# A change to a kernel

A Trainium2 kernel in raw Bass. Each change is traced through the code before it is run; then its result is given, and at the end why.

## The inputs

The reference program's inputs, by name, type and shape:

~~~text
x: float32 [32, 32, 256]
itok_B_1_198: int32 [32]
itok_B_0_7: int32 [32]
L0_cond_weights: float32 [200, 32, 32]
L0_ffn_ln1_w: float32 [256]
L0_ffn_ln2_w: float32 [256]
L0_ffn_wq: float32 [256, 2048]
L0_ffn_wk: float32 [256, 512]
L0_ffn_wv: float32 [256, 512]
L0_ffn_wo: float32 [2048, 256]
L0_ffn_gate_w: float32 [32, 256]
L0_ffn_bias_e: float32 [32]
L0_ffn_weg: float32 [32, 256, 128]
L0_ffn_weu: float32 [32, 256, 128]
L0_ffn_wed: float32 [32, 128, 256]
L0_ffn_wsg: float32 [256, 128]
L0_ffn_wsu: float32 [256, 128]
L0_ffn_wsd: float32 [128, 256]
L1_cond_weights: float32 [8, 32, 32]
L1_ffn_U: float32 [8, 256, 64]
L1_ffn_V: float32 [8, 64, 256]
L1_ffn_W1: float32 [256, 256]
L1_ffn_b1: float32 [256]
L1_ffn_W2: float32 [256, 8]
L1_ffn_b2: float32 [8]
~~~

## The kernel

This version passes the check below. Parts that the changes do not touch are left out, as marked.

~~~python
import numpy as np
import concourse.bass as bass
from concourse import mybir
from contextlib import ExitStack
B, S, H = 32, 32, 256
TOK = B * S
P = 128
NT = TOK // P
BT = P // S
HC = H // P
HQ, HKV, D = 16, 4, 128
GQ = HQ // HKV
NPAIR = HKV // 2
FR = D // 2
NC = 2
CT = NT // NC
CW = TOK // NC
E, K, I = 32, 4, 128
# ... lines 19 to 21 left out
MOE_TILES = TOK * K // P + E
# ... lines 23 to 35 left out
C_PART = C_ROW0 + E
C_PMOD = C_PART + 1
C_TOK = C_PMOD + 1
C_END = C_TOK + NT
# ... lines 40 to 56 left out
def build(nc, x, cond0, cond1, w_cond0, w_cond1, consts, ln1, ln2, wq, wk, wv, wo, gate, bias_e,
          weg, weu, wed, wsg, wsu, wsd, u_t, v_t, w1, b1, w2, b2, out):
    F32, BF16, I32, U32 = mybir.dt.float32, mybir.dt.bfloat16, mybir.dt.int32, mybir.dt.uint32
    ALU, ACT, AX = mybir.AluOpType, mybir.ActivationFunctionType, mybir.AxisListType.X
    ctx = ExitStack()
    with ctx:
        def sb(name, shape, dt=F32):
            return ctx.enter_context(nc.sbuf_tensor(name, shape, dt))
        def sem(name):
            return ctx.enter_context(nc.semaphore(name))
        cst = sb("cst", [P, C_END])
# ... lines 68 to 75 stand in the diff
        ss = sb("ss", [P, NT])
        rs = sb("rs", [P, 3, CT])
        gate_sb = sb("gate_sb", [P, HC, E])
        bias_sb = sb("bias_sb", [P, E])
# ... lines 80 to 92 left out
        rank = sb("rank", [P, NT, E])
# ... lines 94 to 112 left out
        arena = sb("arena", [P, sum(sizes.values())])
# ... lines 114 to 127 left out
        v_sb = part("v").rearrange("p (i n) -> p i n", i=CT)
        pr = part("pr").rearrange("p (n i s b k) -> p n i s b k", n=2, i=2, s=2, b=BT)
        prT = part("prT").rearrange("p (n i s q) -> p n i s q", n=2, i=2, s=2)
        oT = part("oT").rearrange("p (h t) -> p h t", h=HQ)
        GU = E * HC * 2 * I
        wgu_sb = arena[:, 0:GU].rearrange("p (e c m n) -> p e c m n", e=E, c=HC, m=2)
        wed_sb = arena[:, GU:GU + E * H].rearrange("p (e n) -> p e n", e=E)
        GU_EARLY = starts["q"] // (HC * 2 * I)
        assert GU + E * H <= starts["pr"]
# ... lines 137 to 143 stand in the diff
            assert free[0] <= at
            return arena[:, free[0] - n:free[0]]
        xg = late(XB * H).rearrange("p (n t) -> p n t", n=XB)
        xgT = late(2 * H).rearrange("p (n c t) -> p n c t", n=2, c=HC)
# ... lines 148 to 160 left out
        x_again = late(NT * H).rearrange("p (i t) -> p i t", i=NT)
        ut_sb = late(KR // P * H).rearrange("p (m n) -> p m n", n=H)
        vt_sb = late(HC * KR).rearrange("p (c n) -> p c n", c=HC)
        w1_sb = late(HC * H).rearrange("p (c n) -> p c n", c=HC)
        b1_sb = late(HC)
        w2_sb = late(HC * NSUB).rearrange("p (c n) -> p c n", c=HC)
        b2_sb = late(NSUB)
        xd = nc.dram_tensor("normed_tokens", (TOK, H), F32, kind="Internal").ap()
        token_map = nc.dram_tensor("token_map", (E * TOK, 1), I32, kind="Internal").ap()
        yd = nc.dram_tensor("expert_out", (MOE_TILES * P, H), F32, kind="Internal").ap()
        ps = ctx.enter_context(nc.psum_tensor("ps", [P, 8, 512], F32))
        ident = cst[:, C_IDENT:C_COS]
# ... lines 173 to 189 stand in the diff
        scores_filled = sem("scores_filled")
        scores_read = sem("scores_read")
        shifted = sem("shifted")
        exp_done = sem("exp_done")
        probs_ready = sem("probs_ready")
        probsT_filled = sem("probsT_filled")
        probsT_ready = sem("probsT_ready")
        pv_filled = sem("pv_filled")
        o_copied_act = sem("o_copied_act")
        o_copied_dve = sem("o_copied_dve")
        ld_router = sem("ld_router")
        ld_moe = sem("ld_moe")
        ld_again = sem("ld_again")
        ld_l1 = sem("ld_l1")
        x2s_ready = sem("x2s_ready")
        squares_done = sem("squares_done")
        logits_shifted = sem("logits_shifted")
        logits_exp = sem("logits_exp")
        chosen_ready = sem("chosen_ready")
        tri_ready = sem("tri_ready")
        shared_tanh = sem("shared_tanh")
# ... lines 211 to 243 left out
        vx_ready = sem("vx_ready")
        vxT_filled = sem("vxT_filled")
        vxT_ready = sem("vxT_ready")
        o_filled = sem("o_filled")
# ... lines 248 to 263 stand in the diff
        for job in jobs:
            who = "dve" if job[0] in DVE_JOBS else "act"
            count[who] += 1
            freed_by[job] = (dve_freed if who == "dve" else act_freed, count[who])
        def slot(job):
            n = place[job] % 2
            return ps[:, 2 * n:2 * n + 2, :]
        def wait_filled(eng, job):
# ... lines 272 to 278 stand in the diff
        def o_src(b):
            return ps[:, 4 + b, :].rearrange("p (i j q) -> p i j q", i=2, q=S)
# ... lines 281 to 292 stand in the diff
            sp.dma_start(wv_sb[:], wv).then_inc(ld_qkv, 16)
            sp.dma_start(wo_sb[:], wo).then_inc(ld_wo, 16)
            for dst, src in ((gate_sb[:], gate), (bias_sb[:], bias_e.broadcast_to([P, E])),
                             (ln2_sb[:], ln2.broadcast_to([P, H])), (wsg_sb[:], wsg), (wsu_sb[:], wsu), (wsd_sb[:], wsd)):
                sp.dma_start(dst, src).then_inc(ld_router, 16)
            sp.wait_ge(zeros_ready, 1)
            sp.dma_start(token_map.rearrange("(p a n) o -> p a (n o)", p=P, n=P),
                         zeros_i[:, None, :].broadcast_to([P, E * TOK // P // P, P])).then_inc(map_cleared, 16)
            x_rows = xd.rearrange("(i p) t -> p i t", p=P)
            sp.wait_ge(x2s_ready, 1)
            sp.dma_start(x_rows[:, 0:CT, :], xs[:, 0:CT, :]).then_inc(xn_stored, 16)
            sp.wait_ge(rope_done, len(ropes))
            for e0, e1 in ((0, GU_EARLY), (GU_EARLY, E)):
                if e0:
                    sp.wait_ge(scores_filled, 2 * len(units))
                for m, w in enumerate((weg, weu)):
                    sp.dma_start(wgu_sb[:, e0:e1, :, m, :], w[:, e0:e1]).then_inc(ld_moe, 16)
            sp.wait_ge(pv_filled, 2 * len(units))
            sp.dma_start(wed_sb, wed).then_inc(ld_moe, 16)
            sp.wait_ge(x2s_ready, 2)
            sp.dma_start(x_rows[:, CT:NT, :], xs[:, CT:NT, :]).then_inc(xn_stored, 16)
            sp.wait_ge(*freed_by["wo", 1])
            sp.dma_start(x_again, x.rearrange("(i b) c t -> (b c) i t", b=BT)).then_inc(ld_again, 16)
            for dst, src in ((ut_sb, u_t), (vt_sb, v_t), (w1_sb, w1), (b1_sb, b1), (w2_sb, w2),
                             (b2_sb, b2.broadcast_to([P, NSUB]))):
                sp.dma_start(dst, src).then_inc(ld_l1, 16)
            def store_y(n, k):
                sp.wait_ge(y_copied, n + 1)
                sp.dma_start(yd[bass.ds(n * P, P), :], ye[:, k, :]).then_inc(y_stored[k], 16)
            with sp.Fori(0, MOE_TILES // XB) as g:
                for k in range(XB):
                    store_y(g * XB + k, k)
            o_t = out.rearrange("(i b) c t -> i (b c) t", b=BT)
            for i in range(NT):
                sp.wait_ge(final_ready, i + 1)
                sp.dma_start(o_t[i], h_sb[:, i, :]).then_inc(stored, 16)
# ... lines 329 to 340 stand in the diff
                u = units.index((c, g))
                pool.wait_ge(rope_prod, n + 1)
                if u >= 2:
                    pool.wait_ge(scores_filled, 2 * (u - 1))
                a = rope_c[:, n % 2].rearrange("p e (b s) -> p e b s", s=S)
                b = rope_s[:, n % 2].rearrange("p e (b s) -> p e b s", s=S)
                if kind == "k":
                    for s in range(2):
                        lanes = slice(FR * s, FR * s + FR)
# ... lines 350 to 357 left out
            for c in range(NC):
                pool.wait_ge(rows_ready, c + 1)
                for i in range(c * CT, (c + 1) * CT):
                    for k in range(K):
                        pool.indirect_dma_start(out=token_map, out_offset=bass.IndirectOffsetOnAxis(ap=row_i[:, i, k:k + 1], axis=0),
                                                in_=tok_i[:, i:i + 1], in_offset=None).then_inc(scattered, 16)
            pool.wait_ge(blocks_ready, 1)
            pool.wait_ge(scattered, 16 * NT * K)
            pool.indirect_dma_start(out=tile_tok_i[0:MOE_TILES, :], out_offset=None,
                                    in_=token_map.rearrange("(a n) o -> a (n o)", n=P),
                                    in_offset=bass.IndirectOffsetOnAxis(ap=block_i[0:MOE_TILES, :], axis=0)).then_inc(map_gathered, 16)
            pool.wait_ge(tables_ready, 1)
            pool.wait_ge(xn_stored, 32)
            for n in range(MOE_TILES):
                if n >= XB:
                    pool.wait_ge(x_filled, n - XB + 1)
                pool.indirect_dma_start(out=xg[:, n % XB, :], out_offset=None, in_=xd,
                                        in_offset=bass.IndirectOffsetOnAxis(ap=src_i[:, n:n + 1], axis=0)
# ... lines 376 to 378 left out
            for i in range(NT):
                if i >= 2:
                    pool.wait_ge(combined, i - 1)
                for k in range(K):
                    pool.indirect_dma_start(out=yg[:, i % 2, k, :], out_offset=None, in_=yd,
                                            in_offset=bass.IndirectOffsetOnAxis(ap=slot_i[:, i, k:k + 1], axis=0)
# ... lines 385 to 401 stand in the diff
                last.then_inc(act_freed, 1)
            def copy_v(c):
                for n in range(CT // 2):
                    wait_filled(act, ("v", c, n))
                    nc.scalar.activation(v_sb[:, 2 * n:2 * n + 2, :], slot(("v", c, n)), ACT.Copy).then_inc(act_freed, 1)
# ... lines 407 to 410 left out
            def copy_probsT(u):
                for s in range(2):
                    act.wait_ge(probsT_filled, 2 * u + s + 1)
                    nc.scalar.activation(prT[:, s], ps[:, 6 + s, :].rearrange("p (i k t) -> p i k t", i=2, k=2),
                                         ACT.Copy).then_inc(probsT_ready, 1)
            def copy_o(u):
                c, g = units[u]
                for n in range(2):
                    act.wait_ge(pv_filled, 2 * u + n + 1)
# ... lines 420 to 425 stand in the diff
            copy_o(0)
            exps(1)
            copy_probsT(1)
# ... lines 429 to 431 left out
            def squares(c):
                act.wait_ge(dve_freed, freed_by["wo", c][1])
                for i in range(c * CT, (c + 1) * CT):
                    last = nc.scalar.activation(xs[:, i, :], h_sb[:, i, :], ACT.Square, accum_out=ss[:, i:i + 1])
                last.then_inc(squares_done, 1)
            def router(c):
                wait_filled(act, ("x2T", c))
                nc.scalar.activation(xT[:, :, c * CW:(c + 1) * CW], slot(("x2T", c)), ACT.Copy).then_inc(act_freed, 1)
# ... lines 440 to 442 left out
                wait_filled(act, ("shared_gu", c))
                if c:
                    act.wait_ge(ring_filled, place["shared_y", c - 1] + 1)
                nc.scalar.activation(sh[:], slot(("shared_gu", c))[:, 0, :], ACT.Tanh, scale=0.5).then_inc(shared_tanh, 1)
# ... lines 447 to 455 left out
            def copy_x(n, k, first):
# ... lines 457 to 459 left out
                nc.scalar.activation(xgT[:, k % 2], ps[:, k % 2, 0:H].rearrange("p (c t) -> p c t", c=HC),
                                     ACT.Copy).then_inc(x_copied, 1)
            def tanh(n, k, first):
# ... lines 463 to 465 left out
                nc.scalar.activation(th[:, k % 2], ps[:, 2 + k % 2, 0:I], ACT.Tanh, scale=0.5).then_inc(tanh_done, 1)
            def copy_y(n, k, first):
# ... lines 468 to 470 left out
                nc.scalar.activation(ye[:, k, :], ps[:, 6 + k % 2, 0:H], ACT.Copy).then_inc(y_copied, 1)
# ... lines 472 to 498 left out
            for i in range(NT):
                act.wait_ge(z_filled, i + 1)
                nc.scalar.activation(zT[:, i % 2], ps[:, 0, 0:H].rearrange("p (c t) -> p c t", c=HC), ACT.Copy).then_inc(z_copied, 1)
                if i:
                    act.wait_ge(vxT_filled, i)
                    nc.scalar.activation(vxT[:, (i - 1) % 2], ps[:, 5, :].rearrange("p (m t) -> p m t", t=P),
                                         ACT.Copy).then_inc(vxT_ready, 1)
# ... lines 506 to 510 left out
                nc.scalar.activation(al[:, i % 2, 1], al[:, i % 2, 0], ACT.Exp, accum_out=al[:, i % 2, 3, 1:2]).then_inc(alpha_exp, 1)
            act.wait_ge(vxT_filled, NT)
            nc.scalar.activation(vxT[:, (NT - 1) % 2], ps[:, 5, :].rearrange("p (m t) -> p m t", t=P), ACT.Copy).then_inc(vxT_ready, 1)
        @block.vector
        def _(dve):
            step = [0]
            def link(ins):
                step[0] += 1
                ins.then_inc(dve_step, 1)
                dve.wait_ge(dve_step, step[0])
            def rsqrt_mean(c, v, y, t):
                link(nc.vector.tensor_scalar(v, ss[:, c * CT:(c + 1) * CT], 1.0 / H, EPS, ALU.mult, ALU.add))
                link(nc.vector.tensor_scalar(y.bitcast(I32), v.bitcast(I32), -0.5, RSQRT_SEED, ALU.mult, ALU.add))
                for _ in range(3):
# ... lines 525 to 549 stand in the diff
                if n >= 2:
                    dve.wait_ge(rope_done, n - 1)
                y = slot(job).rearrange("p e (b s) -> p e b s", s=S)
                shape = [P, 2, CW // S, S]
                nc.vector.tensor_tensor(rope_c[:, n % 2].rearrange("p e (b s) -> p e b s", s=S), y,
                                        cosT[:, None, None, :].broadcast_to(shape), ALU.mult)
                ins = nc.vector.tensor_tensor(rope_s[:, n % 2].rearrange("p e (b s) -> p e b s", s=S), y[:, ::-1],
                                              sinT[:, :, None, :].broadcast_to(shape), ALU.mult)
                ins.then_inc(dve_freed, 1)
                dve.wait_ge(dve_freed, freed_by[job][1])
# ... lines 560 to 570 left out
            def softmax_norm(u):
                for n in range(2):
# ... lines 573 to 575 left out
                    nc.vector.tensor_tensor(rows_of(n), rows_of(n), st[:, n, 2, :, None].broadcast_to([P, CT * BT, S]),
                                            ALU.mult).then_inc(probs_ready, 1)
            def copy_o(u):
                c, g = units[u]
                for n in range(2):
                    dve.wait_ge(pv_filled, 2 * u + n + 1)
                    for b in range(2, BT):
                        last = nc.vector.tensor_copy(o_dst(g, n, b), o_src(b))
                    last.then_inc(o_copied_dve, 1)
            def residual(c):
                wait_filled(dve, ("wo", c))
                hc = h_sb[:, c * CT:(c + 1) * CT, :]
# ... lines 588 to 594 stand in the diff
                rsqrt_mean(c, v, y, t)
                for i in range(CT):
                    n = c * CT + i
                    last = nc.vector.scalar_tensor_tensor(out=xs[:, n, :], in0=h_sb[:, n, :], scalar=y[:, i:i + 1],
                                                          in1=ln2_sb[:], op0=ALU.mult, op1=ALU.mult)
                last.then_inc(x2s_ready, 1)
            def router_shift(c):
                wait_filled(dve, ("logits", c))
                y = slot(("logits", c))[:, 0, 0:CT * E].rearrange("p (i e) -> p i e", e=E)
# ... lines 604 to 606 left out
                ins.then_inc(dve_freed, 1)
                dve.wait_ge(dve_freed, freed_by["logits", c][1])
                dve.sem_inc(logits_shifted, 1)
            def router_choose(c):
# ... lines 611 to 628 left out
                with nc.allow_low_precision(reason="sums of flags are 0 or 1"):
                    nc.vector.tensor_reduce(chosen[:, tiles, :], picked[:, tiles].rearrange("p i k e -> p i e k"),
                                            AX, ALU.add).then_inc(chosen_ready, 1)
# ... lines 632 to 639 left out
            def shared_hidden(c):
# ... lines 641 to 643 left out
                nc.vector.scalar_tensor_tensor(out=sh[:], in0=sh[:], scalar=0.5, in1=y[:, 1, :],
                                               op0=ALU.mult, op1=ALU.mult).then_inc(dve_freed, 1)
            def rows(c):
                tiles = slice(c * CT, (c + 1) * CT)
                wait_filled(dve, ("rank", c))
                y = slot(("rank", c))[:, 0, 0:CT * E].rearrange("p (i e) -> p i e", e=E)
                link(nc.vector.tensor_copy(rank[:, tiles, :], y))
                link(nc.vector.tensor_tensor(row_of[:, tiles, :], rank[:, tiles, :],
                                             cst[:, None, C_ROW0:C_PART].broadcast_to([P, CT, E]), ALU.add))
                link(nc.vector.tensor_tensor(tmp_ke[:], picked[:, tiles], row_of[:, tiles, None, :].broadcast_to([P, CT, K, E]), ALU.mult))
                link(nc.vector.tensor_reduce(row_f[:, tiles, :], tmp_ke[:], AX, ALU.add))
                nc.vector.tensor_copy(row_i[:, tiles, :], row_f[:, tiles, :]).then_inc(rows_ready, 1)
                if c == 0:
                    dve.sem_inc(dve_freed, 1)
            def tile_tables():
                n_e, c_e, cum, first, done, t = (tab[:, m] for m in range(6))
                link(nc.vector.tensor_copy(n_e, slot(("rank", 1))[:, 1, 0:E]))
                dve.sem_inc(dve_freed, 1)
# ... lines 662 to 667 left out
                tile, mine, before, block = (col[:, m:m + 1] for m in range(4))
# ... lines 669 to 674 left out
                nc.vector.scalar_tensor_tensor(out=block_i[:], in0=mine, scalar=float(TOK // P), in1=block,
                                               op0=ALU.mult, op1=ALU.add).then_inc(blocks_ready, 1)
# ... lines 677 to 687 left out
                wait_filled(dve, ("table", 0))
                y = slot(("table", 0))[:, 0, :]
                link(nc.vector.tensor_copy(expert_of[:], y[0:1, M:2 * M]))
                nc.vector.tensor_copy(src_i[:], y[:, 0:M]).then_inc(dve_freed, 1)
                dve.wait_ge(dve_freed, freed_by["table", 0][1])
                dve.sem_inc(tables_ready, 1)
            def shared_add(c):
                wait_filled(dve, ("shared_y", c))
                hc = h_sb[:, c * CT:(c + 1) * CT, :]
                ins = nc.vector.tensor_tensor(hc, slot(("shared_y", c)).rearrange("p b (i t) -> p (b i) t", t=H), hc, ALU.add)
                ins.then_inc(dve_freed, 1)
                dve.wait_ge(dve_freed, freed_by["shared_y", c][1])
                if c == 0:
                    dve.wait_ge(ld_again, 16)
                link(nc.vector.tensor_tensor(hc, hc, x_again[:, c * CT:(c + 1) * CT, :], ALU.add))
            nc.vector.memset(ones[:], 1.0)
            nc.vector.memset(zeros_i[:], 0).then_inc(zeros_ready, 1)
            nc.vector.tensor_copy(tok_i[:], cst[:, C_TOK:C_END]).then_inc(tok_ready, 1)
            nc.vector.tensor_copy(tri[:], cst[:, C_TRI:C_IOTA]).then_inc(tri_ready, 1)
            for job in qk_jobs(0, 0):
                rope(job)
            softmax_shift(0)
            for n, job in enumerate(qk_jobs(0, 1)):
                rope(job)
# ... lines 712 to 722 left out
            for n, job in enumerate(qk_jobs(1, 1)):
                rope(job)
# ... lines 725 to 727 left out
                    second_norm(0)
            copy_o(2)
            softmax_shift(3)
            router_shift(0)
# ... lines 732 to 742 stand in the diff
            rows(1)
            tile_tables()
            shared_add(1)
            def hidden(n, k, first):
                dve.wait_ge(tanh_done, n + 1)
                g, u = ps[:, 2 + k % 2, 0:I], ps[:, 2 + k % 2, I:2 * I]
                nc.vector.scalar_tensor_tensor(out=ga[:, k % 2], in0=th[:, k % 2], scalar=1.0, in1=g,
                                               op0=ALU.add, op1=ALU.mult).then_inc(ga_made, 1)
                dve.wait_ge(ga_made, n + 1)
                if not first:
                    dve.wait_ge(h_filled, n - 1)
                nc.vector.tensor_tensor(hm[:, k % 2], ga[:, k % 2], u, ALU.mult).then_inc(h_made, 1)
            def copy_h(n, k, first):
# ... lines 756 to 758 left out
                nc.vector.tensor_copy(hmT[:, k % 2], ps[:, 4 + k % 2, 0:P]).then_inc(h_copied, 1)
# ... lines 760 to 783 left out
            def finish(i):
                dve.wait_ge(o_filled, i + 1)
                nc.vector.tensor_tensor(h_sb[:, i, :], ps[:, 6 + i % 2, 0:H], h_sb[:, i, :], ALU.add).then_inc(final_ready, 1)
            combine(0)
            for i in range(NT):
# ... lines 789 to 801 left out
                nc.vector.tensor_tensor(vx[:, i % 2].rearrange("p (k r) -> p k r", r=R),
                                        ps[:, 2 + i % 2, :].rearrange("p (k r) -> p k r", r=R),
                                        a[:, 2, :, None].broadcast_to([P, NSUB, R]), ALU.mult).then_inc(vx_ready, 1)
                if i:
                    finish(i - 1)
            finish(NT - 1)
        @block.tensor
        def _(pe):
            def claim(job):
# ... lines 811 to 835 stand in the diff
                            w = wk_sb[:, hc, g, e, :] if job[0] == "k" else wq_sb[:, hc, g, job[3], e, :]
# ... lines 837 to 842 stand in the diff
                    for n in range(2):
                        i = c * CT + 2 * job[2] + n
                        for hc in range(HC):
                            last = nc.tensor.matmul(slot(job)[:, n, :], xT[:, hc, i * P:(i + 1) * P], wv_sb[:, hc, :],
                                                    start=(hc == 0), stop=(hc == HC - 1))
                    last.then_inc(ring_filled, 1)
            def scores(u):
                pe.wait_ge(rope_done, (u + 1) * (GQ + 1))
                if u:
                    pe.wait_ge(o_copied_act, 2 * u)
                for n in range(2):
                    bank = ps[:, 4 + n, :].rearrange("p (i s b k) -> p i b s k", i=2, s=2, b=BT)
                    for i in range(2):
                        for b in range(BT):
                            blk = (2 * n + i) * BT + b
                            for e in range(2):
                                last = nc.tensor.matmul(bank[:, i, b], q_sb[:, u % 2, e, blk].rearrange("p j q -> p (j q)"),
# ... lines 860 to 867 stand in the diff
                        pe.wait_ge(o_copied_dve, 2 * u)
                    for i in range(2):
                        for s in range(2):
# ... lines 871 to 892 stand in the diff
                pe.wait_ge(o_copied_dve, 4 * (c + 1))
                if c == 0:
                    pe.wait_ge(ld_wo, 16)
                y = slot(("wo", c)).rearrange("p b (i t) -> p (b i) t", t=H)
                for i in range(CT):
                    for h in range(HQ):
# ... lines 899 to 919 stand in the diff
                for i in range(CT):
                    for hc in range(HC):
                        last = nc.tensor.transpose(slot(("x2T", c))[:, hc, i * P:(i + 1) * P],
                                                   xs[:, c * CT + i, hc * P:(hc + 1) * P], ident)
                last.then_inc(ring_filled, 1)
            def router(c):
                pe.wait_ge(act_freed, freed_by["x2T", c][1])
# ... lines 927 to 932 left out
                        last = nc.tensor.matmul(slot(("logits", c))[:, 0, i * E:(i + 1) * E], xT[:, hc, n * P:(n + 1) * P],
                                                gate_sb[:, hc, :], start=(hc == 0), stop=(hc == HC - 1))
# ... lines 935 to 938 left out
                        last = nc.tensor.matmul(slot(("shared_gu", c))[:, m, :], w[:, hc, :], xT[:, hc, c * CW:(c + 1) * CW],
                                                start=(hc == 0), stop=(hc == HC - 1))
                last.then_inc(ring_filled, 1)
            def ranks(c):
                claim(("rank", c))
                pe.wait_ge(chosen_ready, c + 1)
                if c == 0:
                    pe.wait_ge(tri_ready, 1)
                for i in range(CT):
                    n = c * CT + i
                    y = slot(("rank", c))[:, 0, i * E:(i + 1) * E]
                    last = nc.tensor.matmul(y, tri[:], chosen[:, n, :], start=True, stop=(n == 0))
                    for m in range(n):
                        last = nc.tensor.matmul(y, ones[:], chosen[:, m, :], start=False, stop=(m == n - 1))
                if c == NC - 1:
                    for m in range(NT):
                        last = nc.tensor.matmul(slot(("rank", c))[:, 1, 0:E], ones[:], chosen[:, m, :],
                                                start=(m == 0), stop=(m == NT - 1))
                last.then_inc(ring_filled, 1)
            def shared_out(c):
                claim(("shared_y", c))
                pe.wait_ge(*freed_by["shared_gu", c])
                y = slot(("shared_y", c)).rearrange("p b (i t) -> p (b i) t", t=H)
# ... lines 962 to 973 stand in the diff
            claim(("table", 0))
            pe.wait_ge(tile_tok_ready, 1)
            M = MOE_TILES
            nc.tensor.transpose(slot(("table", 0))[:, 0, 0:M], tile_tok[0:M], ident[0:M, 0:M])
            nc.tensor.transpose(slot(("table", 0))[0:1, 0, M:2 * M], col[0:M, 1:2], ident[0:M, 0:M]).then_inc(ring_filled, 1)
            shared_out(1)
            pe.wait_ge(ld_moe, 16 * 5)
            pe.wait_ge(*freed_by["shared_y", 1])
# ... lines 982 to 1003 left out
            def transpose_h(n, k, first):
# ... lines 1005 to 1007 left out
                nc.tensor.transpose(ps[:, 4 + k % 2, 0:P], hm[:, k % 2], ident).then_inc(h_filled, 1)
            def down(n, k, first):
# ... lines 1010 to 1013 left out
                nc.tensor.matmul(ps[:, 6 + k % 2, 0:H], hmT[:, k % 2], w, start=True, stop=True).then_inc(y_filled, 1)
# ... lines 1015 to 1048 left out
            gate_up(n, 3, False)
            transpose_h(n - 1, 2, False)
            down(n - 2, 1, False)
            transpose_h(n, 3, False)
            down(n - 1, 2, False)
            down(n, 3, False)
            pe.wait_ge(ld_l1, 16 * 6)
            pe.wait_ge(y_copied, MOE_TILES)
            def transpose_vx(i):
                pe.wait_ge(vx_ready, i + 1)
                for m in range(KR // P):
                    last = nc.tensor.transpose(ps[:, 5, m * P:(m + 1) * P], vx[:, i % 2, m * P:(m + 1) * P], ident)
                last.then_inc(vxT_filled, 1)
            def low_rank_out(i):
# ... lines 1063 to 1065 left out
                for m in range(KR // P):
                    last = nc.tensor.matmul(ps[:, 6 + i % 2, 0:H], vxT[:, i % 2, m, :], ut_sb[:, m, :],
# ... lines 1068 to 1104 left out
def layout(a):
    def g(name):
        return np.asarray(a[name])
    def feat(w, n):
        return w.reshape(HC, P, n).transpose(1, 0, 2)
# ... lines 1110 to 1117 stand in the diff
        "wv": feat(g("L0_ffn_wv"), HKV * D),
        "wo": g("L0_ffn_wo").reshape(HQ, D, H).transpose(1, 0, 2),
        "gate": feat(g("L0_ffn_gate_w").T, E), "bias_e": g("L0_ffn_bias_e").reshape(1, E),
        "weg": g("L0_ffn_weg").reshape(E, HC, P, I).transpose(2, 0, 1, 3),
        "weu": g("L0_ffn_weu").reshape(E, HC, P, I).transpose(2, 0, 1, 3),
        "wed": g("L0_ffn_wed").transpose(1, 0, 2),
        "wsg": feat(g("L0_ffn_wsg"), I), "wsu": feat(g("L0_ffn_wsu"), I), "wsd": g("L0_ffn_wsd"),
        "u_t": g("L1_ffn_U").transpose(0, 2, 1).reshape(KR // P, P, H).transpose(1, 0, 2),
# ... lines 1126 to 1140 left out
~~~

## The check

Each version is built for the chip and then run in the instruction-level simulator with its race detector on. The run must end, and the outputs must be finite and agree with the reference within bounds. A version can fail by a data race, a semaphore race, a deadlock, NaN or inf, wrong values, a read of memory that it has not written, or a refusal by the build. The simulator fills memory that was never written with NaN and refuses most reads of bytes that still belong to an earlier tile. The race detector takes semaphore waits and drains, with what follows from them, as order. Queue order serves between TensorE's matmuls and transposes, except in the row-tile case below; on another engine it does not order a compute instruction's write after an earlier compute instruction's read, whatever the distance. It also counts as data races, when nothing orders them, two engines on one PSUM bank and 32-partition quadrant, reads included; two matmuls from different row tiles of one tiling mode into one bank and quadrant; and two Pool instructions in which different Q7 cores both read or both write the same 16 partitions, the cores being counted from each operand's start partition. A wait on an engine's compute instruction covers its earlier compute instructions. Most reads of SBUF or PSUM bytes last written under another tensor's name are refused, padding included.

## Change 1, to the kernel above

~~~diff
--- before.py
+++ after.py
@@ -68,8 +68,7 @@
         h_sb = sb("h_sb", [P, NT, H])
         xs = sb("xs", [P, NT, H])
         xT = sb("xT", [P, HC, TOK])
-        cond_sb = sb("cond_sb", [P, 2, NT], I32)
-        cidx = sb("cidx", [P, 2, NT], I32)
+        subj = sb("subj", [B, 2], I32)
         wbd = sb("wbd", [P, 2, NT, P])
         ln1_sb = sb("ln1_sb", [P, HC])
         ln2_sb = sb("ln2_sb", [P, H])
@@ -137,7 +136,7 @@
         st = sb("st", [P, 2, 3, CT * BT])
         XB = 4
         x_first = arena[:, starts["oT"]:starts["oT"] + NT * H].rearrange("p (i t) -> p i t", i=NT)
-        wst = arena[:, starts["oT"] + NT * H:starts["oT"] + NT * (H + 2 * S)].rearrange("p (m i s) -> p m i s", m=2, s=S)
+        mix = arena[0:B, starts["oT"] + NT * H:starts["oT"] + NT * H + 2 * S * S].rearrange("b (m n) -> b m n", m=2)
         free = [starts["pr"]]
         def late(n):
             free[0] += n
@@ -173,17 +172,18 @@
         cosT = cst[:, C_COS:C_SIN]
         sinT = cst[:, C_SIN:C_MASK].rearrange("p (e s) -> p e s", e=2)
         mask = cst[:, C_MASK:C_TRI]
+        ld_subj = sem("ld_subj")
         ld_first = sem("ld_first")
+        ld_x = sem("ld_x")
         ld_qkv = sem("ld_qkv")
         ld_wo = sem("ld_wo")
-        cidx_ready = sem("cidx_ready")
-        wst_loaded = [sem(f"wst_loaded{m}") for m in range(2)]
-        wbd_ready = sem("wbd_ready")
+        mix_gathered = [sem(f"mix_gathered{m}") for m in range(2)]
+        wbd_zeroed = sem("wbd_zeroed")
+        wbd_ready = [sem(f"wbd_ready{m}") for m in range(2)]
         ring_filled = sem("ring_filled")
         act_freed = sem("act_freed")
         dve_freed = sem("dve_freed")
         dve_step = sem("dve_step")
-        xs_ready = sem("xs_ready")
         k_zeroed = sem("k_zeroed")
         rope_prod = sem("rope_prod")
         rope_done = sem("rope_done")
@@ -248,16 +248,15 @@
         final_ready = sem("final_ready")
         stored = sem("stored")
         units = [(c, g) for c in range(NC) for g in range(NPAIR)]
-        DVE_JOBS = ("k", "q", "wo", "logits", "shared_gu", "rank", "table", "shared_y")
-        jobs = [("cond", c) for c in range(NC)] + [("xT", c) for c in range(NC)]
+        DVE_JOBS = ("cond", "k", "q", "wo", "logits", "shared_gu", "rank", "table", "shared_y")
+        jobs = [("cond", 0), ("cond", 1), ("xT", 0)]
         def qk_jobs(c, g):
             return [("k", c, g)] + [("q", c, g, j) for j in range(GQ)]
         def v_jobs(c):
             return [("v", c, n) for n in range(CT // 2)]
-        jobs += qk_jobs(0, 0) + v_jobs(0) + qk_jobs(0, 1) + qk_jobs(1, 0) + v_jobs(1)
-        jobs += [("wo", 0)] + qk_jobs(1, 1) + [("x2T", 0), ("logits", 0), ("shared_gu", 0), ("wo", 1)]
-        jobs += [("rank", 0), ("shared_y", 0), ("x2T", 1), ("logits", 1), ("shared_gu", 1), ("rank", 1)]
-        jobs += [("table", 0), ("shared_y", 1)]
+        jobs += qk_jobs(0, 0) + [("xT", 1)] + v_jobs(0) + qk_jobs(0, 1) + qk_jobs(1, 0) + v_jobs(1)
+        jobs += [("wo", 0)] + qk_jobs(1, 1) + [("x2T", 0), ("logits", 0), ("shared_gu", 0), ("rank", 0), ("shared_y", 0)]
+        jobs += [("wo", 1), ("x2T", 1), ("logits", 1), ("shared_gu", 1), ("rank", 1), ("table", 0), ("shared_y", 1)]
         place = {job: n for n, job in enumerate(jobs)}
         freed_by = {}
         count = {"act": 0, "dve": 0}
@@ -272,7 +271,6 @@
             eng.wait_ge(ring_filled, place[job] + 1)
         ropes = [job for job in jobs if job[0] in ("k", "q")]
         rope_no = {job: n for n, job in enumerate(ropes)}
-        N_FIRST = 3 + 2 * BT
         def o_dst(g, n, b):
             heads = oT[:, 2 * g * GQ:2 * (g + 1) * GQ, :]
             return heads.rearrange("p j (n i b q) -> p n b i j q", n=2, b=BT, q=S)[:, n, b]
@@ -281,12 +279,10 @@
         block = ctx.enter_context(nc.Block())
         @block.sync
         def _(sp):
+            sp.dma_start(subj[:, 0:1], cond0).then_inc(ld_subj, 16)
+            sp.dma_start(subj[:, 1:2], cond1).then_inc(ld_subj, 16)
+            sp.dma_start(x_first, x.rearrange("(i b) c t -> (b c) i t", b=BT)).then_inc(ld_x, 16)
             sp.dma_start(cst[:], consts).then_inc(ld_first, 16)
-            for m, cond in enumerate((cond0, cond1)):
-                for q in range(BT):
-                    sp.dma_start(cond_sb[S * q:S * q + S, m, :],
-                                 cond[q:q + 1, :].broadcast_to([S, NT])).then_inc(ld_first, 16)
-            sp.dma_start(x_first, x.rearrange("(i b) c t -> (b c) i t", b=BT)).then_inc(ld_first, 16)
             sp.dma_start(ln1_sb[:], ln1).then_inc(ld_first, 16)
             sp.dma_start(wk_sb[:], wk).then_inc(ld_qkv, 16)
             sp.dma_start(wq_sb[:], wq).then_inc(ld_qkv, 16)
@@ -329,12 +325,11 @@
             sp.wait_ge(stored, 16 * NT)
         @block.gpsimd
         def _(pool):
-            pool.wait_ge(cidx_ready, 1)
+            pool.wait_ge(ld_subj, 32)
             for m, w in enumerate((w_cond0, w_cond1)):
-                for i in range(NT):
-                    pool.indirect_dma_start(out=wst[:, m, i, :], out_offset=None, in_=w,
-                                            in_offset=bass.IndirectOffsetOnAxis(ap=cidx[:, m, i:i + 1], axis=0)
-                                            ).then_inc(wst_loaded[m], 16)
+                pool.indirect_dma_start(out=mix[:, m, :], out_offset=None, in_=w,
+                                        in_offset=bass.IndirectOffsetOnAxis(ap=subj[:, m:m + 1], axis=0)
+                                        ).then_inc(mix_gathered[m], 16)
             pool.wait_ge(k_zeroed, 1)
             for n, job in enumerate(ropes):
                 kind, c, g = job[:3]
@@ -385,17 +380,23 @@
                                             ).then_inc(picked_up[i % 2], 16)
         @block.scalar
         def _(act):
+            act.wait_ge(wbd_zeroed, 1)
+            for m in range(2):
+                act.wait_ge(mix_gathered[m], 16)
+                for q in range(BT):
+                    act.dma_start(wbd[S * q:S * q + S, m, :, S * q:S * q + S],
+                                  mix[q:B:BT, m, :].rearrange("i (c d) -> c i d", c=S)).then_inc(wbd_ready[m], 16)
             for c in range(NC):
                 wait_filled(act, ("cond", c))
                 y = slot(("cond", c)).rearrange("p b (i t) -> p (b i) t", t=H)
                 for i in range(CT):
-                    nc.scalar.activation(xs[:, c * CT + i, :], y[:, i, :], ACT.Square,
-                                         accum_out=ss[:, c * CT + i:c * CT + i + 1])
-                nc.scalar.activation(h_sb[:, c * CT:(c + 1) * CT, :], y, ACT.Copy).then_inc(act_freed, 1)
-            for c in range(NC):
+                    last = nc.scalar.activation(xs[:, c * CT + i, :], y[:, i, :], ACT.Square,
+                                                accum_out=ss[:, c * CT + i:c * CT + i + 1])
+                last.then_inc(squares_done, 1)
+            def copy_xT(c):
                 wait_filled(act, ("xT", c))
                 if c == 0:
-                    act.wait_ge(ld_first, 16 * N_FIRST)
+                    act.wait_ge(ld_first, 32)
                 for hc in range(HC):
                     last = nc.scalar.activation(xT[:, hc, c * CW:(c + 1) * CW], slot(("xT", c))[:, hc, :], ACT.Copy,
                                                 scale=ln1_sb[:, hc:hc + 1])
@@ -420,6 +421,8 @@
                     for b in range(2):
                         last = nc.scalar.activation(o_dst(g, n, b), o_src(b), ACT.Copy)
                     last.then_inc(o_copied_act, 1)
+            copy_xT(0)
+            copy_xT(1)
             copy_v(0)
             exps(0)
             copy_probsT(0)
@@ -525,25 +528,18 @@
                     link(nc.vector.scalar_tensor_tensor(out=t, in0=y, scalar=-0.5, in1=y, op0=ALU.mult, op1=ALU.mult))
                     link(nc.vector.tensor_tensor(t, t, v, ALU.mult))
                     link(nc.vector.scalar_tensor_tensor(out=y, in0=t, scalar=1.5, in1=y, op0=ALU.add, op1=ALU.mult))
-            nc.vector.memset(wbd[:], 0.0)
+            nc.vector.memset(wbd[:], 0.0).then_inc(wbd_zeroed, 1)
             nc.vector.memset(k_sb[:], 0.0).then_inc(k_zeroed, 1)
-            dve.wait_ge(ld_first, 16 * N_FIRST)
-            nc.vector.tensor_scalar(cidx[:], cond_sb[:], float(S), cst[:, C_PMOD:C_PMOD + 1],
-                                    ALU.mult, ALU.add).then_inc(cidx_ready, 1)
-            for m in range(2):
-                dve.wait_ge(wst_loaded[m], 16 * NT)
-                for q in range(BT):
-                    last = nc.vector.tensor_copy(wbd[S * q:S * q + S, m, :, S * q:S * q + S], wst[S * q:S * q + S, m])
-                last.then_inc(wbd_ready, 1)
-                if m == 0:
-                    for c in range(NC):
-                        dve.wait_ge(act_freed, freed_by["cond", c][1])
-                        v, y, t = rs[:, 0], rs[:, 1], rs[:, 2]
-                        rsqrt_mean(c, v, y, t)
-                        for i in range(CT):
-                            n = c * CT + i
-                            last = nc.vector.tensor_scalar(xs[:, n, :], h_sb[:, n, :], y[:, i:i + 1], None, ALU.mult)
-                        last.then_inc(xs_ready, 1)
+            for c in range(NC):
+                wait_filled(dve, ("cond", c))
+                nc.vector.tensor_copy(h_sb[:, c * CT:(c + 1) * CT, :], slot(("cond", c)).rearrange("p b (i t) -> p (b i) t", t=H))
+                v, y, t = rs[:, 0], rs[:, 1], rs[:, 2]
+                dve.wait_ge(squares_done, c + 1)
+                rsqrt_mean(c, v, y, t)
+                for i in range(CT):
+                    n = c * CT + i
+                    last = nc.vector.tensor_scalar(xs[:, n, :], h_sb[:, n, :], y[:, i:i + 1], None, ALU.mult)
+                last.then_inc(dve_freed, 1)
             def rope(job):
                 n = rope_no[job]
                 wait_filled(dve, job)
@@ -588,7 +584,7 @@
                 y = slot(("wo", c)).rearrange("p b (i t) -> p (b i) t", t=H)
                 nc.vector.tensor_tensor(hc, y, hc, ALU.add).then_inc(dve_freed, 1)
             def second_norm(c):
-                dve.wait_ge(squares_done, c + 1)
+                dve.wait_ge(squares_done, NC + c + 1)
                 if c == 0:
                     dve.wait_ge(ld_router, 16 * 6)
                 v, y, t = rs[:, 0], rs[:, 1], rs[:, 2]
@@ -732,11 +728,11 @@
             softmax_norm(3)
             shared_hidden(0)
             router_choose(0)
+            rows(0)
             copy_o(3)
+            shared_add(0)
             residual(1)
             second_norm(1)
-            rows(0)
-            shared_add(0)
             router_shift(1)
             router_choose(1)
             shared_hidden(1)
@@ -811,25 +807,29 @@
                 n = place[job]
                 if n >= 2:
                     pe.wait_ge(*freed_by[jobs[n - 2]])
-            pe.wait_ge(wbd_ready, 1)
-            pe.wait_ge(ld_first, 16 * N_FIRST)
+            pe.wait_ge(wbd_ready[0], 16 * BT)
+            pe.wait_ge(ld_x, 16)
             for c in range(NC):
                 claim(("cond", c))
                 y = slot(("cond", c)).rearrange("p b (i t) -> p (b i) t", t=H)
                 for i in range(CT):
                     last = nc.tensor.matmul(y[:, i, :], wbd[:, 0, c * CT + i, :], x_first[:, c * CT + i, :], start=True, stop=True)
                 last.then_inc(ring_filled, 1)
-            for c in range(NC):
+            def transpose_first(c):
                 claim(("xT", c))
-                pe.wait_ge(xs_ready, c + 1)
+                if c == 0:
+                    pe.wait_ge(ld_first, 32)
+                pe.wait_ge(*freed_by["cond", c])
                 for i in range(CT):
                     for hc in range(HC):
                         last = nc.tensor.transpose(slot(("xT", c))[:, hc, i * P:(i + 1) * P],
                                                    xs[:, c * CT + i, hc * P:(hc + 1) * P], ident)
                 last.then_inc(ring_filled, 1)
-            def project_qk(c, g):
+            def project_qk(c, g, before=None):
                 pe.wait_ge(act_freed, freed_by["xT", c][1])
-                for job in qk_jobs(c, g):
+                for n, job in enumerate(qk_jobs(c, g)):
+                    if n == GQ and before is not None:
+                        transpose_probs(before)
                     claim(job)
                     for e in range(2):
                         for hc in range(HC):
@@ -837,6 +837,9 @@
                             last = nc.tensor.matmul(slot(job)[:, e, :], w, xT[:, hc, c * CW:(c + 1) * CW],
                                                     start=(hc == 0), stop=(hc == HC - 1))
                     last.then_inc(ring_filled, 1)
+                if before is not None:
+                    attend(before, 0)
+                    attend(before, 1)
             def project_v(c):
                 for job in v_jobs(c):
                     claim(job)
@@ -860,8 +863,7 @@
                                                         k_sb[:, u % 2, e, blk].rearrange("p s k -> p (s k)"),
                                                         start=(e == 0), stop=(e == 1))
                     last.then_inc(scores_filled, 1)
-            def attend(u):
-                c, g = units[u]
+            def transpose_probs(u):
                 for n in range(2):
                     pe.wait_ge(probs_ready, 2 * u + n + 1)
                     if u and n == 0:
@@ -871,22 +873,23 @@
                             last = nc.tensor.transpose(ps[:, 6 + n, (2 * i + s) * P:(2 * i + s + 1) * P],
                                                        pr[:, n, i, s].rearrange("p b k -> p (b k)"), ident)
                     last.then_inc(probsT_filled, 1)
-                for n in range(2):
-                    if n == 0:
-                        pe.wait_ge(probsT_ready, 2 * u + 2)
-                        pe.wait_ge(act_freed, freed_by["v", c, CT // 2 - 1][1])
-                    else:
-                        pe.wait_ge(o_copied_act, 2 * u + 1)
-                        pe.wait_ge(o_copied_dve, 2 * u + 1)
-                    for i in range(2):
-                        for s in range(2):
-                            kv = 2 * g + s
-                            for b in range(BT):
-                                rows = slice(S * b, S * b + S)
-                                last = nc.tensor.matmul(ps[:, 4 + b, (2 * i + s) * P:(2 * i + s + 1) * P],
-                                                        v_sb[rows, 2 * n + i, kv * D:(kv + 1) * D],
-                                                        prT[rows, n, i, s, :], start=True, stop=True)
-                    last.then_inc(pv_filled, 1)
+            def attend(u, n):
+                c, g = units[u]
+                if n == 0:
+                    pe.wait_ge(probsT_ready, 2 * u + 2)
+                    pe.wait_ge(act_freed, freed_by["v", c, CT // 2 - 1][1])
+                else:
+                    pe.wait_ge(o_copied_act, 2 * u + 1)
+                    pe.wait_ge(o_copied_dve, 2 * u + 1)
+                for i in range(2):
+                    for s in range(2):
+                        kv = 2 * g + s
+                        for b in range(BT):
+                            rows = slice(S * b, S * b + S)
+                            last = nc.tensor.matmul(ps[:, 4 + b, (2 * i + s) * P:(2 * i + s + 1) * P],
+                                                    v_sb[rows, 2 * n + i, kv * D:(kv + 1) * D],
+                                                    prT[rows, n, i, s, :], start=True, stop=True)
+                last.then_inc(pv_filled, 1)
             def project_o(c):
                 claim(("wo", c))
                 pe.wait_ge(o_copied_act, 4 * (c + 1))
@@ -899,21 +902,6 @@
                         last = nc.tensor.matmul(y[:, i, :], oT[:, h, i * P:(i + 1) * P], wo_sb[:, h, :],
                                                 start=(h == 0), stop=(h == HQ - 1))
                 last.then_inc(ring_filled, 1)
-            pe.wait_ge(ld_qkv, 48)
-            project_qk(0, 0)
-            project_v(0)
-            scores(0)
-            project_qk(0, 1)
-            attend(0)
-            scores(1)
-            project_qk(1, 0)
-            project_v(1)
-            attend(1)
-            scores(2)
-            project_o(0)
-            project_qk(1, 1)
-            attend(2)
-            scores(3)
             def transpose_second(c):
                 claim(("x2T", c))
                 pe.wait_ge(x2s_ready, c + 1)
@@ -962,12 +950,28 @@
                 for i in range(CT):
                     last = nc.tensor.matmul(y[:, i, :], sh[:, i * P:(i + 1) * P], wsd_sb[:], start=True, stop=True)
                 last.then_inc(ring_filled, 1)
+            transpose_first(0)
+            pe.wait_ge(ld_qkv, 48)
+            project_qk(0, 0)
+            transpose_first(1)
+            project_v(0)
+            scores(0)
+            project_qk(0, 1, before=0)
+            scores(1)
+            project_qk(1, 0, before=1)
+            project_v(1)
+            scores(2)
+            project_o(0)
+            project_qk(1, 1, before=2)
+            scores(3)
             transpose_second(0)
             router(0)
-            attend(3)
+            transpose_probs(3)
+            ranks(0)
+            attend(3, 0)
+            shared_out(0)
+            attend(3, 1)
             project_o(1)
-            ranks(0)
-            shared_out(0)
             transpose_second(1)
             router(1)
             ranks(1)
@@ -1110,8 +1114,8 @@
     wq = g("L0_ffn_wq").reshape(HC, P, NPAIR, 2, GQ, FR, 2).transpose(1, 0, 2, 4, 6, 3, 5)
     wk = g("L0_ffn_wk").reshape(HC, P, NPAIR, 2, FR, 2).transpose(1, 0, 2, 5, 3, 4)
     return {
-        "x": g("x"), "cond0": g("itok_B_1_198").reshape(NT, BT).T, "cond1": g("itok_B_0_7").reshape(NT, BT).T,
-        "w_cond0": g("L0_cond_weights").reshape(-1, S), "w_cond1": g("L1_cond_weights").reshape(-1, S),
+        "x": g("x"), "cond0": g("itok_B_1_198").reshape(B, 1), "cond1": g("itok_B_0_7").reshape(B, 1),
+        "w_cond0": g("L0_cond_weights").reshape(-1, S * S), "w_cond1": g("L1_cond_weights").reshape(-1, S * S),
         "consts": constants(),
         "ln1": g("L0_ffn_ln1_w").reshape(HC, P).T, "ln2": g("L0_ffn_ln2_w").reshape(1, H),
         "wq": wq.reshape(P, HC, NPAIR, GQ, 2, P), "wk": wk.reshape(P, HC, NPAIR, 2, P),
~~~

### Trace

1. The hunks, in order.
 - `cond_sb` and `cidx` go; `subj` [32, 2] I32 comes.
 - `wst` goes; `mix` is arena[0:32], 2 x 1024 columns at `oT` + 2048.
 - Semaphores: `ld_subj`, `ld_x`, `mix_gathered[2]`, `wbd_zeroed` and the list `wbd_ready[2]` come; `cidx_ready`, `wst_loaded` and `xs_ready` go.
 - "cond" becomes a DVE job; the job list is reordered (xT 1 after the first qk, rank 0 and shared_y 0 before wo 1).
 - `N_FIRST` goes.
 - SP loads `subj` and x first, then `cst` and `ln1`.
 - Pool does two gathers into `mix`.
 - ACT issues 8 DMAs from `mix` to `wbd`; its cond loop only squares; `copy_xT` becomes a function with two calls.
 - DVE copies cond from PSUM to `h_sb` and normalises.
 - `second_norm` waits for `NC + c + 1`.
 - DVE moves `rows(0)` and `shared_add(0)` before `residual(1)`.
 - PE: first waits, `transpose_first`, a split `attend`, and a new call order.
 - Host layouts of cond0, cond1 and the two weight tables change.

2. Sizes and gathers. `oT` holds 16 x 512 = 8192 columns, since it is viewed as HQ heads of CW tokens. `mix` ends at 2048 + 2048 = 4096, inside it. `subj[:, m:m + 1]` gives 32 row indices into a table of rows of 1024, which matches `mix[:, m, :]`. Pool waits `ld_subj` 32, the full count of both loads. This closes.

3. Fill of `wbd`. The destination is partitions 32q..32q+31, then i = 0..7, then 32 columns. The source is `mix[q:B:BT, m, :].rearrange("i (c d) -> c i d", c=S)`: its leading dim c steps 32 elements, and i steps four partitions in a later dim. Read flat, wbd[32q+c, m, i, 32q+d] = mix[q+4i, m, 32c+d], and batch 4i+q agrees with x's "(i b) c t". The Trainium skill's DMA page says an SBUF-side pattern whose non-leading dim steps partitions builds, runs and mis-addresses. Whether the simulator models that or reads flat is not shown. This is a real defect for the chip, but not a certain verdict here.

4. Who waits for the m = 1 half? The four DMAs do `.then_inc(wbd_ready[m], 16)`. PE waits `pe.wait_ge(wbd_ready[0], 16 * BT)`, that is 64. No changed line waits on `wbd_ready[1]`. A left-out line is the same text before and after, and before the change `wbd_ready` was one semaphore and not a list, so an unchanged line is not expected to index it. Formerly the m = 1 copies were DVE instructions, and any later wait on DVE covered them. Now they are DMAs, and waits on ACT's later instructions do not cover DMA completion.
 The source of m = 1 is `oT` columns 3072..4095, heads 6 and 7 on partitions 0..31. `copy_o(0)` with g = 0 writes heads 0..7. ACT writes blocks b 0,1 and DVE writes b 2,3 there, with no wait on those DMA reads. That is an unordered read and write.

5. The cond PSUM reads. Job ("cond", 0) has place 0, so slot 0 is banks 0 and 1, all 128 partitions. PE's last matmul increments `ring_filled` to 1. ACT does `wait_filled(act, ("cond", c))` and squares `y[:, i, :]` for i = 0..3; i = 0,1 lie in bank 0 and i = 2,3 in bank 1. DVE does `wait_filled(dve, ("cond", c))`, then at once `nc.vector.tensor_copy(h_sb[...], slot(("cond", c))...)`.
 Does anything order the two? DVE's `dve.wait_ge(squares_done, c + 1)` comes after the copy. ACT has no wait on DVE's copy before its squares. Both wake on the same value, `ring_filled` 1. For c = 1 the banks are 2 and 3 and the shape is the same: both wait for 2. DVE reaches it after normalising c = 0, but ACT still does not wait for DVE's copy, and DVE's copy does not wait for ACT's second squares.
 So ACT and DVE read the same bank and all four quadrants with no order. The Trainium skill's PSUM page lists ScalarE-read against VectorE-read as a collision, and the check counts reads as well. This race follows from the printed lines on every schedule.

6. Rest of the first norm. `squares_done` goes 1, 2 in the cond loop and 3, 4 in `squares(c)`; `second_norm` waits 3 and 4. This agrees. `ss` and `xs` are written by ACT before `squares_done`, and DVE overwrites `xs` after that wait. `dve_freed` is 1 and 2 for the two cond jobs, matching the new `DVE_JOBS`. `claim(("xT", 0))` waits for cond 0. `ld_first` reaches 32 with `cst` and `ln1`. These close.

7. Ring order. PE's calls give cond 0, cond 1, xT 0, five qk, xT 1, two v, five qk, five qk, two v, wo 0, five qk, x2T 0, logits 0, shared_gu 0, rank 0, shared_y 0, wo 1, x2T 1 and so on. That matches `jobs`. In `project_qk` with `before`, n == GQ is the fifth job, and transposing there uses banks 6 and 7, not the ring. This closes.

8. The DVE move: `rows(0)`, `copy_o(3)`, `shared_add(0)`, `residual(1)`. Inside, `shared_add(0)` has `if c == 0: dve.wait_ge(ld_again, 16)`. The only printed source is SP's load into `x_again`, issued after `sp.wait_ge(x2s_ready, 2)` and `sp.wait_ge(*freed_by["wo", 1])`. The second `x2s_ready` comes from `second_norm(1)`, and wo 1 is freed by `residual(1)`. Both now stand after `shared_add(0)` on the same DVE stream.
 So DVE waits for SP and SP waits for DVE. Formerly both came before `shared_add(0)`. This is a cycle, a certain hang if the run gets there.

9. Which is met first? Step 8 occurs after four attention units. Step 5 occurs at the first PSUM use of the kernel, as soon as `ring_filled` is 1. Step 4's `oT` conflict also comes before the hang. A detector that acts as accesses run meets step 5 first. If races were reported only after a completed run, the hang would be what is seen.

10. Weighing. The version is expected to fail. The earliest fault certain by the printed order is the cond slot in banks 0 and 1, read by ACT's Square and by DVE's `tensor_copy` with no semaphore between them. Next come the m = 1 DMAs that nobody awaits, then the `ld_again` cycle. The transposed source of step 3 is an added risk of wrong values or a refusal. The forecast is a data race, with the hang as the main alternative.

Verdict before the run: it fails with a data race (chance of passing: 2 in 100).

### Result

The version was refused by the build.

~~~text
AssertionError: Cannot rearrange SBTensorHandle or PSumTensorHandle across different partitions
  line 1142, in kernel: build(nc, **args)
  line 381, in build: @block.scalar
  line 388, in _: mix[q:B:BT, m, :].rearrange("i (c d) -> c i d", c=S)).then_inc(wbd_ready[m], 16)
~~~

## Trying a fix

Step 3 found it: line 388 makes c of `mix[q:B:BT, m, :]` the leading dim, and the rearrange refuses to cross partitions. Staging in DRAM supplies the reordering. Steps 4, 5 and 8, and DVE's unawaited `cst` read, are mended too.

~~~diff
--- before.py
+++ after.py
@@ -168,4 +168,5 @@
         token_map = nc.dram_tensor("token_map", (E * TOK, 1), I32, kind="Internal").ap()
         yd = nc.dram_tensor("expert_out", (MOE_TILES * P, H), F32, kind="Internal").ap()
+        mix_d = nc.dram_tensor("mix_rows", (2, B, S * S), F32, kind="Internal").ap()
         ps = ctx.enter_context(nc.psum_tensor("ps", [P, 8, 512], F32))
         ident = cst[:, C_IDENT:C_COS]
@@ -179,4 +180,5 @@
         ld_wo = sem("ld_wo")
         mix_gathered = [sem(f"mix_gathered{m}") for m in range(2)]
+        mix_stored = sem("mix_stored")
         wbd_zeroed = sem("wbd_zeroed")
         wbd_ready = [sem(f"wbd_ready{m}") for m in range(2)]
@@ -384,7 +386,9 @@
             for m in range(2):
                 act.wait_ge(mix_gathered[m], 16)
+                act.dma_start(mix_d[m], mix[:, m, :]).then_inc(mix_stored, 16)
+                act.wait_ge(mix_stored, 16 * (m + 1))
+                blocks = mix_d[m].rearrange("(i q) (c d) -> q c i d", q=BT, c=S)
                 for q in range(BT):
-                    act.dma_start(wbd[S * q:S * q + S, m, :, S * q:S * q + S],
-                                  mix[q:B:BT, m, :].rearrange("i (c d) -> c i d", c=S)).then_inc(wbd_ready[m], 16)
+                    act.dma_start(wbd[S * q:S * q + S, m, :, S * q:S * q + S], blocks[q]).then_inc(wbd_ready[m], 16)
             for c in range(NC):
                 wait_filled(act, ("cond", c))
@@ -533,7 +537,7 @@
             for c in range(NC):
                 wait_filled(dve, ("cond", c))
+                dve.wait_ge(squares_done, c + 1)
                 nc.vector.tensor_copy(h_sb[:, c * CT:(c + 1) * CT, :], slot(("cond", c)).rearrange("p b (i t) -> p (b i) t", t=H))
                 v, y, t = rs[:, 0], rs[:, 1], rs[:, 2]
-                dve.wait_ge(squares_done, c + 1)
                 rsqrt_mean(c, v, y, t)
                 for i in range(CT):
@@ -694,4 +698,6 @@
                 ins.then_inc(dve_freed, 1)
                 dve.wait_ge(dve_freed, freed_by["shared_y", c][1])
+            def add_again(c):
+                hc = h_sb[:, c * CT:(c + 1) * CT, :]
                 if c == 0:
                     dve.wait_ge(ld_again, 16)
@@ -699,4 +705,5 @@
             nc.vector.memset(ones[:], 1.0)
             nc.vector.memset(zeros_i[:], 0).then_inc(zeros_ready, 1)
+            dve.wait_ge(ld_first, 32)
             nc.vector.tensor_copy(tok_i[:], cst[:, C_TOK:C_END]).then_inc(tok_ready, 1)
             nc.vector.tensor_copy(tri[:], cst[:, C_TRI:C_IOTA]).then_inc(tri_ready, 1)
@@ -734,4 +741,5 @@
             residual(1)
             second_norm(1)
+            add_again(0)
             router_shift(1)
             router_choose(1)
@@ -740,4 +748,5 @@
             tile_tables()
             shared_add(1)
+            add_again(1)
             def hidden(n, k, first):
                 dve.wait_ge(tanh_done, n + 1)
@@ -897,4 +906,5 @@
                 if c == 0:
                     pe.wait_ge(ld_wo, 16)
+                    pe.wait_ge(wbd_ready[1], 16 * BT)
                 y = slot(("wo", c)).rearrange("p b (i t) -> p (b i) t", t=H)
                 for i in range(CT):
~~~

The DRAM pattern here may reorder its dims, and every SBUF side keeps partitions in dim 0. ACT awaits both stores, so `mix` is read before `oT` is reused; DVE reads the cond banks after ACT; the `x_again` add follows `second_norm(1)`. The main risk is the new PE order: `attend(1, 1)` now precedes `project_v(1)`, and where ACT copies v is left out. A name used in left-out lines or a further unawaited load could also show. Chance of passing: 64 in 100.

The patched version passed the check.

The pass confirms the DRAM staging and the PE order that the forecast feared; the patched version was not run on a chip. The patch cures the fault for the check. It gives up the direct fill from `mix` and lets DVE's cond copy start only after ACT's squares; ACT squaring `h_sb` after that copy would serve too. The other hunks were not tested alone, and the `wbd_ready[1]` wait guesses at a left-out reader.

## Why change 1 failed

The rule that decides the case is the builder's own: a rearrange of an SBUF or PSUM handle may not move the partition axis out of dim 0. The Trainium skill's DMA page gives the ground for it, since an SBUF-side access pattern takes its partition from dim 0 alone, and it advises doing the blocking with separate DMAs or on the DRAM side.

Before the change, each partition gathered its own row into `wst`, and the DVE `tensor_copy` into `wbd` kept every row on its partition.

On a chip. The build refuses this version, so no program exists and nothing reaches a chip.

The trace in hindsight. Step 3 went wrong in its weighing. It derived that i "steps four partitions in a later dim", then left the line as "not a certain verdict here", because it asked only how the simulator reads such a pattern. Step 10 mentioned a refusal only as an added risk. The page says that such a pattern builds, so the refusal is the builder's own check; the step should still have weighed it first, because the build precedes any race or hang. Step 9 ranked faults only by run time and left the build out.

The trace also missed that DVE lost its wait on `ld_first`, although `tok_i` and `tri` are copied from `cst`.

No version that still had the faults of steps 4, 5 and 8 was run. By the printed lines the missing order of step 5 and the cycle of step 8 are real, and the patched version removes both. In it only the awaited stores read `mix`, so the `oT` conflict of step 4 is gone; whether any left-out line waited for the m = 1 half of `wbd` is not shown.

To carry over. In raw Bass, when a change rearranges a view of an SBUF or PSUM tensor, for a DMA or for any other instruction, check that the partition axis stays in dim 0 after the rearrange; if it does not, expect the builder to refuse it before any ordering question arises.
